# A change to a kernel

A Trainium2 kernel in raw Bass. Each change is traced through the code before it is run; then its result is given, and at the end why.

## The inputs

From the reference program:

~~~python
kernel_name = 'mk_perceiver_d1_seqx_r4_b5f8c8'
~~~

The reference program's inputs, by name, type and shape:

~~~text
x: float32 [64, 32, 256]
ctx_768: float32 [64, 257, 192]
L0_xattn_Wq: float32 [256, 256]
L0_xattn_bq: float32 [256]
L0_xattn_Wk: float32 [192, 256]
L0_xattn_bk: float32 [256]
L0_xattn_Wv: float32 [192, 256]
L0_xattn_bv: float32 [256]
L0_xattn_Wo: float32 [256, 256]
L0_xattn_bo: float32 [256]
L0_attn_W: float32 [256, 256]
L0_attn_proj: float32 [256]
L0_attn_concat_w: float32 [256, 512]
L0_attn_concat_b: float32 [256]
L0_ffn_Wg: float32 [8, 256]
L0_ffn_W1: float32 [8, 1024, 256]
L0_ffn_b1: float32 [8, 1024]
L0_ffn_Wo: float32 [256, 512]
L0_ffn_bo: float32 [256]
~~~

## The kernel

This version passes the check below. Parts that the changes do not touch are left out, as marked.

~~~python
from contextlib import ExitStack
import numpy as np
import concourse.bass as bass
from concourse import mybir
ALU = mybir.AluOpType
ACT = mybir.ActivationFunctionType
AX = mybir.AxisListType
F32 = mybir.dt.float32
F32R = mybir.dt.float32r
F16 = mybir.dt.float16
I32 = mybir.dt.int32
T, NQ, C, CK, NK = 64, 32, 256, 192, 257
NKP = 258
NT = T * NQ
NTILE = NT // 128
# ... lines 16 to 24 left out
C_ID = 0
# ... lines 26 to 56 left out
def build(nc, d, out, vx_d, y_d, g_d):
    ctx = ExitStack()
    with ctx:
        def sem(name):
            return ctx.enter_context(nc.semaphore(name))
        B = [ctx.enter_context(nc.psum_tensor(f"bank{i}", [128, 512], F32)) for i in range(8)]
        top = [0]
        def area(start, end):
            top[0] = [BASE + int(start * KB), BASE + int(end * KB)]
        def put(name, shape, dt=F32):
            size = 2 if dt == F16 else 4
            for n in shape[1:]:
                size *= n
            size = -(-size // 32) * 32
            at, end = top[0]
            assert at + size <= end, (name, at + size - end)
            top[0][0] += size
            return nc.alloc_sbuf_tensor_at(name, shape, dt, offset=at)
        area(0, 27)
        cst = put("cst", [128, C_END])
        xb = put("xb", [128, NTILE, C])
        bcol = put("bcol", [128, 8])
        bcc = put("bcc", [128, 3, C])
# ... lines 80 to 97 left out
        Wo = put("Wo", [128, 2, C])
        WaR = put("WaR", [128, 2, 2, C], F32R)
        WcR = put("WcR", [128, 2, 2, 2 * C], F32R)
        ident = cst[:, C_ID:C_ID + 128]
# ... lines 102 to 167 left out
        wA = put("wA", [128, 2, 2 * C])
        wH = put("wH", [128, 2, 2 * C], F32R)
        wL = put("wL", [128, 2, 2 * C], F32R)
        Wq = put("Wq", [128, 2, C])
        base = put("base", [128, C])
# ... lines 173 to 176 left out
        Mb = put("Mb", [128, 2, C])
# ... lines 178 to 194 left out
        xa = xb
        cf = cst
        gm = cf[:, C_GM:C_GM + 4]
        om = cf[:, C_OM:C_OM + 4]
        pP = [B[2], B[3]]
        pT = [B[4], B[5]]
        pO = [B[6], B[7]]
        NST = 16
        def whalves(n):
            if n == 0:
                return [WaR[:, w, :, :].rearrange("p k n -> p (k n)") for w in range(2)]
            return [WcR[:, w, n - 1, :] for w in range(2)]
        with nc.Block() as block:
            @block.sync
            def _(sp):
# ... lines 210 to 217 left out
                for i, w in enumerate(("Wk", "Wv")):
                    o = i * C
                    sp.dma_start(wA[:, 0, o:o + C], d[w][0:128, :]).then_inc(s_w, 16)
                    sp.dma_start(wA[0:64, 1, o:o + C], d[w][128:192, :]).then_inc(s_w, 16)
                    sp.dma_start(wA[64:128, 1, o:o + C], d[w][128:192, :]).then_inc(s_w, 16)
# ... lines 223 to 235 left out
                sp.dma_start(bcc[:, :, :], bcast(d["brow"], 128)).then_inc(s_w3, 16)
# ... lines 237 to 245 left out
                for w in range(2):
                    sp.dma_start(bass.AP(tensor=vx_d.tensor, offset=w * 4 * T * 260,
# ... lines 248 to 258 left out
                for j in range(2, NPAIR):
# ... lines 260 to 270 left out
                    if j == 22:
                        sp.wait_ge(s_t0, 8)
                        sp.dma_start(xb[0:64, :, :], xbd[0]).then_inc(s_xb, 16)
                        sp.dma_start(xb[64:128, :, :], xbd[1]).then_inc(s_xb, 16)
            @block.gpsimd
            def _(g):
# ... lines 277 to 283 left out
                def rstd(c):
# ... lines 285 to 288 left out
                    g.tensor_tensor(rs[:, k], mv[:, k, 1], epw[:, 0, k], ALU.add).then_inc(s_ep, 1)
# ... lines 290 to 299 left out
                def split(j, n):
# ... lines 301 to 306 left out
                    if n < 2:
                        g.tensor_scalar(hA[:, b, n, :, :], cx[:, b, n, :, :], 1.0, None, ALU.mult).then_inc(s_hi, 1)
# ... lines 309 to 317 left out
                def spread(i):
# ... lines 319 to 322 left out
                    g.tensor_tensor(QH[:, i % 2, :, :].rearrange("p g (h q) -> p g h q", h=4),
                                    qh[:, :, i, :].unsqueeze(2).broadcast_to([128, 4, 4, NQ]),
                                    gm.unsqueeze(1).unsqueeze(3).broadcast_to([128, 4, 4, NQ]), ALU.mult
                                    ).then_inc(s_qb, 1)
                    g.tensor_tensor(QL[:, i % 2, :, :].rearrange("p g (h q) -> p g h q", h=4),
                                    ql[:, :, i, :].unsqueeze(2).broadcast_to([128, 2, 4, NQ]),
                                    gm.unsqueeze(1).unsqueeze(3).broadcast_to([128, 2, 4, NQ]), ALU.mult
# ... lines 330 to 332 left out
                for i in range(T):
# ... lines 334 to 359 left out
                    if 47 <= i < 47 + NTILE:
                        m = i - 47
                        g.tensor_tensor(xb[:, m, :], xb[:, m, :], base[:, :], ALU.add).then_inc(s_xbb, 1)
                        g.wait_ge(s_xbb, m + 1)
            @block.vector
            def _(v):
# ... lines 366 to 372 left out
                def xnorm(c):
                    v.wait_ge(s_mv, 4 * c + 4)
                    v.wait_ge(s_rs, c + 1)
                    for n in range(4 * c, 4 * c + 4):
                        v.tensor_scalar(xa[:, n, :], xa[:, n, :], mv[:, n, 0:1], rs[:, n:n + 1],
                                        ALU.subtract, ALU.mult).then_inc(s_xn, 1)
                def qevac(c):
                    for m in range(2):
# ... lines 381 to 383 left out
                        v.tensor_scalar(qT[:, m, :], pT[m][:, :], bcol[:, m:m + 1], 0.25, ALU.add, ALU.mult
# ... lines 385 to 409 left out
                vs = B[6][0:T, 0:C].rearrange("p (g c) -> p g c", g=4)
# ... lines 411 to 414 left out
                v.tensor_tensor(base[:, :], B[7][:, 0:C], bcc[:, 0, :], ALU.add).then_inc(s_basee, 1)
# ... lines 416 to 421 left out
                def negmax(i, p):
# ... lines 423 to 425 left out
                    v.tensor_scalar(nm[:, i % 2, 2 * p:2 * p + 2], mx[:, i % 2, 2 * p:2 * p + 2], CLAMP, -1.0,
                                    ALU.min, ALU.mult).then_inc(s_nm, 1)
                def klow(i, m):
                    v.wait_ge(s_ke, 4 * i + 2 * m + 2)
                    for gg in range(2):
                        r = slice(64 * gg, 64 * gg + 64)
                        o = slice(64 * (1 - gg), 128 - 64 * gg)
                        v.scalar_tensor_tensor(out=KS[o, i % 2, 2 * m + gg, :], in0=pP[(3 * i + m) % 2][r, 0:NKP],
                                               scalar=bcol[r, 2 + m:3 + m], in1=KS[r, i % 2, 2 * m + gg, :].bitcast(F32),
                                               op0=ALU.add, op1=ALU.subtract).then_inc(s_kl, 1)
# ... lines 436 to 445 left out
                def otsum(i):
                    v.wait_ge(s_ot, i + 1)
                    v.tensor_reduce(OT[:, :, :].rearrange("p m (b t) -> p m b t", t=T)[:, :, :, i],
                                    pO[i % 2][:, 0:C].rearrange("p (m h q) -> p m q h", m=2, h=4), AX.X, ALU.add
# ... lines 450 to 454 left out
                def rmask(i):
                    v.wait_ge(s_rc, i + 1)
                    v.tensor_tensor(rm[:, i % 2, :, :], rc[:, i % 2, :].unsqueeze(2).broadcast_to([128, 4, 4]),
                                    om.unsqueeze(1).broadcast_to([128, 4, 4]), ALU.mult).then_inc(s_rm, 1)
                def norm(i):
                    v.wait_ge(s_rm, i + 1)
                    v.tensor_tensor(Mb[:, i % 2, :].rearrange("p (g h c) -> p g h c", g=4, h=4),
                                    pO[i % 2][:, 0:260].rearrange("p (g c) -> p g c", g=4)[:, :, 0:64]
                                    .rearrange("p g (h c) -> p g h c", h=4),
                                    rm[:, i % 2, :, :].unsqueeze(3).broadcast_to([128, 4, 4, 16]), ALU.mult
# ... lines 465 to 506 left out
            def _(a):
                def qchunk(c):
                    for k in range(2):
# ... lines 510 to 512 left out
                        a.activation(xnT[:, k, :], pT[k][:, :], ACT.Copy).then_inc(s_t0e, 1)
                qchunk(0)
                for j in range(2):
                    a.wait_ge(s_cx[j], 48)
                    for n in range(2):
                        a.activation(hA[:, j, n, :, :], cx[:, j, n, :, :], ACT.Copy).then_inc(s_hi, 1)
# ... lines 519 to 527 left out
                def vevac(i):
# ... lines 529 to 532 left out
                    a.activation(Vs[:, i % 3, :, :, 0:64],
                                 pP[n % 2][:, :].rearrange("p (c g e) -> p c g e", c=2, g=4), ACT.Copy
                                 ).then_inc(s_ve, 1)
                def tevac(i):
# ... lines 537 to 540 left out
                    a.activation(PTt[:, i % 2, :], pP[n % 2][0:96, 384:512], ACT.Copy).then_inc(s_tte, 1)
                def ptevac(i, p):
                    a.wait_ge(s_t, 2 * i + p + 1)
                    a.activation(PT[:, i % 2, p, :, :].rearrange("p a b -> p (a b)"), pT[p][:, :], ACT.Copy
# ... lines 545 to 550 left out
                for i in range(-1, T + 2):
# ... lines 552 to 571 left out
                    if i in (8, 10, 28):
                        n = (8, 10, 28).index(i)
                        a.wait_ge([s_w2, s_w2, s_ws][n], [48, 48, 16][n])
                        a.activation(whalves(n)[0], wA[:, n % 2, :], ACT.Copy).then_inc(s_wsh, 1)
            @block.tensor
            def _(t):
                t.wait_ge(s_c, 48)
                def qturn(c):
                    for k in range(2):
                        if c:
                            t.wait_ge(s_pte[k], 16 * c - 10)
                        for j in range(4 * c, 4 * c + 4):
                            t.wait_ge(s_xn, j + 1)
                            mm = t.transpose(pT[k][:, 128 * (j % 4):128 * (j % 4) + 128], xa[:, j, 128 * k:128 * k + 128],
                                             ident)
# ... lines 587 to 618 left out
                def vproj(i):
                    n = 3 * i + 2
                    wait_pp(n)
                    for c in range(2):
                        for e, (x, w) in enumerate(terms((i // 2) % 2, i % 2)):
                            mm = t.matmul(pP[n % 2][:, C * c:C * c + C], x[:, 128 * c:128 * c + 128], w[:, C:2 * C],
# ... lines 625 to 637 left out
                def transp(i, p):
# ... lines 639 to 647 left out
                    for gg in range(2):
                        for c in range(2):
                            o = 256 * gg + 128 * c
                            mm = t.transpose(pT[p][:, o:o + 128], Pm[:, i % 2, 2 * p + gg, 128 * c:128 * c + 128], ident)
                    mm.then_inc(s_t, 1)
                def tail(i):
# ... lines 654 to 658 left out
                    t.transpose(pP[n % 2][0:96, 384:512], Pt[:, i % 2, :], ident).then_inc(s_tt, 1)
# ... lines 660 to 678 left out
                def gather(i):
                    t.wait_ge(s_m, i + 1)
                    for m in range(2):
                        mm = t.transpose(pO[i % 2][:, 128 * m:128 * m + 128], Mb[:, i % 2, 128 * m:128 * m + 128], ident)
# ... lines 683 to 687 left out
                for k in range(2):
                    K = 128 - 64 * k
                    mm = t.matmul(B[6][0:T, 0:C], c256[0:K, k, :], wA[0:K, k, C:2 * C], start=(k == 0), stop=(k == 1))
                mm.then_inc(s_vx, 1)
                for k in range(2):
                    mm = t.matmul(B[7][:, 0:C], bcol[:, 4 + k:5 + k].broadcast_to([128, 128]), Wo[:, k, :],
# ... lines 694 to 728 left out
        xn = put("xn", [128, 4, C])
        area(155, 207.75)
        stg = put("stg", [128, 3, 1024])
        keep3 = top[0][0]
        XY = put("XY", [128, 2, 4, 512])
# ... lines 734 to 736 left out
        AT = put("AT", [128, 4, 128])
        zs = put("zs", [128, 2, 512])
        yn = put("yn", [128, 4, C])
        gh = put("gh", [128, 2, 512])
        u_y = sem("u_y")
        u_x = sem("u_x")
# ... lines 743 to 746 left out
        u_xn = sem("u_xn")
# ... lines 748 to 760 left out
        u_ate = sem("u_ate")
        u_xy = sem("u_xy")
        u_ye = sem("u_ye")
        u_cb = sem("u_cb")
        u_o = sem("u_o")
        u_z = sem("u_z")
        u_zt = sem("u_zt")
        u_b2 = sem("u_b2")
# ... lines 769 to 772 left out
        f_yn = sem("f_yn")
        f_yd = sem("f_yd")
        f_t = sem("f_t")
        f_hi = sem("f_hi")
        f_g = sem("f_g")
# ... lines 778 to 782 left out
        w_h = sem("w_h")
        w_l = sem("w_l")
# ... lines 785 to 787 left out
        m10 = cst[:, C_M01 + 1:C_M01 + 2]
        uses = [(("y", 0, h), u_x, h + 1) for h in range(2)]
        for k in range(7):
            if 0 <= k - 1 < 4:
                uses += [(("h", k - 1, m), u_he, 2 * (k - 1) + m + 1) for m in range(2)]
            if 0 <= k - 2 < 4:
                uses += [(("at", k - 2), u_ate, k - 1)]
# ... lines 795 to 809 stand in the diff
            return B[place[key] % 8]
        def w1(q, part):
            o = (q // 2) * 4096 + part * 2048 + (q % 2) * 1024
            return W1[:, o:o + 1024]
        def load_piece(sp, q):
            if q >= NW:
                sp.wait_ge(w_l, q - NW + 1)
            sp.dma_start(stg[:, q % NW, :], d["W1T"][q // 2, 128 * (q % 2):128 * (q % 2) + 128, :]
                         ).then_inc(w_d[q % NW], 16)
        def highs(a, q):
            a.wait_ge(w_d[q % NW], 16 * (q // NW + 1))
            if q >= 10:
                a.wait_ge(u_y, 8)
            if q >= 12:
                a.wait_ge(u_xy, 16)
                a.wait_ge(u_b2, 16)
            a.activation(w1(q, 0), stg[:, q % NW, :], ACT.Copy).then_inc(w_h, 1)
# ... lines 827 to 833 stand in the diff
            def _(sp):
                sp.wait_ge(s_ote, T)
                for k in range(7):
                    for q in PIECES[k]:
                        load_piece(sp, q)
                    c = k - 2
                    if 0 <= c < 4:
# ... lines 841 to 847 stand in the diff
            def _(t):
                t.wait_ge(s_ote, T)
                t.wait_ge(s_w2, 48)
                t.wait_ge(s_wsd, 6)
                def take(*key):
                    n = place[key]
                    if n >= 8:
                        _, s, val = uses[n - 8]
                        t.wait_ge(s, val)
                    return B[n % 8]
                def attended(c):
                    for h in range(2):
                        b = take("y", c, h)
                        for jj in range(2):
                            j = 4 * c + 2 * h + jj
                            for m in range(2):
# ... lines 864 to 870 stand in the diff
                        t.wait_ge(u_tl, 2 * c + 2)
                        for m in range(2):
                            b = take("h", c, m)
                            e = 0
# ... lines 875 to 881 left out
                    if 0 <= c < 4:
                        b = take("at", c)
                        t.wait_ge(u_a, 2 * c + 2)
                        for j in range(4):
                            mm = t.transpose(b[:, 128 * j:128 * j + 128], Ab[:, c % 2, j, :], ident)
                        mm.then_inc(u_at, 1)
                    c = k - 1
                    if 0 <= c < 4:
                        b = take("s", c)
# ... lines 891 to 896 left out
                    if 0 <= c < 4:
                        for j in range(4):
                            b = take("xy", c, j)
                            e = 0
                            for h in range(2):
                                s = slice(128 * j, 128 * j + 128)
                                for x, w in ((xTh, 0), (xTh, 1), (xTl, 0)):
# ... lines 904 to 928 stand in the diff
                        t.wait_ge(f_hi, 2 * c + 2)
                        for j in range(4):
                            for h in range(2):
                                mm = t.matmul(b[:, E * j:E * j + E], gh[:, h, 128 * j:128 * j + 128], WgT[:, h, :],
                                              start=(h == 0), stop=(h == 1))
                        mm.then_inc(f_g, 1)
                    if k < 4:
                        for h in range(2):
                            b = take("t", k, h)
                            for j in range(4):
# ... lines 939 to 945 stand in the diff
                cnt = [0]
                def link(ins):
                    cnt[0] += 1
                    ins.then_inc(u_ch, 1)
# ... lines 950 to 952 left out
                def gate(c):
                    k = slice(4 * c, 4 * c + 4)
                    v.wait_ge(f_g, c + 1)
                    v.tensor_copy(gl[:, k, :], bank("g", c)[:, 0:4 * E].rearrange("p (n e) -> p n e", e=E)
                                  ).then_inc(f_gl, 1)
                    v.wait_ge(f_gl, c + 1)
                    link(v.tensor_reduce(gs[:, 0, k], gl[:, k, :], AX.X, ALU.max))
                    v.tensor_tensor(gl[:, k, :], gl[:, k, :], bc(gs[:, 0, k]), ALU.subtract).then_inc(f_gs, 1)
                def choose(c):
                    k = slice(4 * c, 4 * c + 4)
                    v.wait_ge(f_ge, c + 1)
                    link(v.tensor_reduce(gs[:, 1, k], gl[:, k, :], AX.X, ALU.add))
                    link(v.reciprocal(gs[:, 2, k], gs[:, 1, k]))
                    link(v.tensor_tensor(gl[:, k, :], gl[:, k, :], bc(gs[:, 2, k]), ALU.mult))
                    for j in range(4 * c, 4 * c + 4):
                        v.max(g8[:, j, :], gl[:, j, :]).then_inc(f_gt, 1)
                    for j in range(4 * c, 4 * c + 4):
                        v.wait_ge(f_gt, 8 * c + j - 4 * c + 1)
                        v.max_index(gi[:, j, :], g8[:, j, :], gl[:, j, :]).then_inc(f_gt, 1)
                    v.wait_ge(f_gt, 8 * c + 8)
                    link(v.tensor_copy(gs[:, 0:2, k], gi[:, k, 0:2].rearrange("p n a -> p a n")))
                    iot = cst[:, C_IOTA:C_IOTA + 8].unsqueeze(1).broadcast_to([128, 4, E])
                    v.tensor_tensor(oh[:, 0, k, :], iot, bc(gs[:, 0, k]), ALU.is_equal)
                    link(v.tensor_tensor(oh[:, 1, k, :], iot, bc(gs[:, 1, k]), ALU.is_equal))
                    link(v.tensor_tensor(Mk[:, k, :], oh[:, 0, k, :], oh[:, 1, k, :], ALU.add))
                    for j in range(4 * c, 4 * c + 4):
                        link(v.tensor_tensor(cum[:, j + 1, :], cum[:, j, :], Mk[:, j, :], ALU.add))
                    link(v.tensor_tensor(gs[:, 2, k], g8[:, k, 0], g8[:, k, 1], ALU.add))
                    link(v.tensor_scalar(gs[:, 2, k], gs[:, 2, k], 1e-9, None, ALU.add))
                    link(v.reciprocal(gs[:, 3, k], gs[:, 2, k]))
                    link(v.tensor_tensor(cmb[:, :, k], g8[:, k, 0:2].rearrange("p n a -> p a n"),
                                         gs[:, 3, k].unsqueeze(1).broadcast_to([128, 2, 4]), ALU.mult))
# ... lines 985 to 987 left out
                def first(k):
                    for h in range(2):
# ... lines 990 to 992 left out
                        v.tensor_tensor(xb[:, j:j + 2, :], bank("y", k, h)[:, :].rearrange("p (a c) -> p a c", a=2),
                                        xb[:, j:j + 2, :], ALU.add).then_inc(u_x, 1)
                    for j in range(4):
                        v.wait_ge(u_x, 2 * k + j // 2 + 1)
                        v.bn_stats(st[:, 4 * k + j, :], xb[:, 4 * k + j, :]).then_inc(u_st, 1)
# ... lines 998 to 1001 left out
                for k in range(7):
                    if k < 4:
                        v.wait_ge(u_rs, k + 1)
                        if k:
                            v.wait_ge(u_t, 2 * k)
                            v.wait_ge(u_b2, 4 * k)
                        for j in range(4):
# ... lines 1009 to 1019 stand in the diff
                        if c:
                            v.wait_ge(u_a, 2 * c)
                        for h in range(2):
                            r = slice(64 * h, 64 * h + 64)
                            v.tensor_tensor(L[r, :, :],
                                            bank("s", c)[r, :].rearrange("p (j h s) -> p j h s", h=2, s=64)[:, :, h, :],
                                            cst[r, C_MN:C_MN + 64].unsqueeze(1).broadcast_to([64, 4, 64]), ALU.add
# ... lines 1027 to 1031 left out
                    if 0 <= c < 4:
                        v.wait_ge(u_ex, c + 1)
                        link(v.tensor_reduce(sm[:, 1, :], L[:, :, :], AX.X, ALU.add))
                        link(v.reciprocal(sm[:, 2, :], sm[:, 1, :]))
                        v.wait_ge(u_az, 1)
                        for h in range(2):
                            r = slice(64 * h, 64 * h + 64)
                            v.tensor_tensor(Ab[r, c % 2, :, 64 * h:64 * h + 64], L[r, :, :],
                                            sm[r, 2, :].unsqueeze(2).broadcast_to([64, 4, 64]), ALU.mult
                                            ).then_inc(u_a, 1)
                    c = k - 2
                    if 0 <= c < 4:
                        for h in range(2):
                            v.wait_ge(u_o, 2 * c + h + 1)
# ... lines 1046 to 1048 left out
                            v.tensor_tensor(zs[:, h, :].rearrange("p (a c) -> p a c", a=2),
                                            bank("ay", c, h)[:, :].rearrange("p (a c) -> p a c", a=2),
                                            XY[:, c % 2, 2 * h:2 * h + 2, 0:C], ALU.add).then_inc(u_z, 1)
                    c = k - 2
                    if 0 <= c < 4:
                        for h in range(2):
                            v.wait_ge(u_zt, 2 * c + h + 1)
                            v.wait_ge(u_b2, 4 * c + 4)
                            j = 4 * c + 2 * h
                            v.scalar_tensor_tensor(out=xb[:, j:j + 2, :],
                                                   in0=zs[:, h, :].rearrange("p (a c) -> p a c", a=2), scalar=m01,
                                                   in1=xb[:, j:j + 2, :], op0=ALU.mult, op1=ALU.add).then_inc(u_x3, 1)
                        for j in range(4 * c, 4 * c + 4):
                            v.wait_ge(u_x3, j // 2 + 1)
                            v.bn_stats(st[:, j, :], xb[:, j, :]).then_inc(f_st, 1)
# ... lines 1064 to 1076 stand in the diff
                        v.wait_ge(f_rs, c + 1)
                        if c:
                            v.wait_ge(f_t, 2 * c)
                            v.wait_ge(f_yd, 16 * c)
                        for j in range(4):
# ... lines 1082 to 1088 stand in the diff
                g.wait_ge(s_ote, T)
                g.memset(Ab[:, :, :, :], 0.0).then_inc(u_az, 1)
                cnt = [0]
                def rstd(c, ready, done):
                    k = slice(4 * c, 4 * c + 4)
                    g.wait_ge(ready, 4 * c + 4)
                    g.tensor_tensor(rs[:, k], mv[:, k, 1], epw[:, 0, k], ALU.add).then_inc(u_e, 1)
# ... lines 1096 to 1099 left out
                for k in range(7):
                    if 0 <= k - 1 < 4:
                        c = k - 1
                        for j in range(4):
# ... lines 1104 to 1110 stand in the diff
                        rstd(k + 1, u_mv, u_rs)
                    for q in PIECES[k][1:]:
                        lows(g, q)
# ... lines 1114 to 1119 stand in the diff
                        for m in range(2):
                            a.wait_ge(u_h, 2 * c + m + 1)
                            if c:
                                a.wait_ge(u_sc, c)
                            a.activation(hp[:, m, :], bank("h", c, m)[:, :], ACT.Tanh).then_inc(u_he, 1)
                    c = k - 2
                    if 0 <= c < 4:
                        a.wait_ge(u_at, c + 1)
                        if c:
                            a.wait_ge(u_o, 2 * c)
                        a.activation(AT[:, :, :].rearrange("p j n -> p (j n)"), bank("at", c)[:, :], ACT.Copy
                                     ).then_inc(u_ate, 1)
                    c = k - 1
                    if 0 <= c < 4:
                        for j in range(4):
                            a.wait_ge(u_xy, 4 * c + j + 1)
                            if c >= 2:
                                a.wait_ge(u_z, 2 * (c - 1))
                            a.activation(XY[:, c % 2, j, :], bank("xy", c, j)[:, :], ACT.Copy).then_inc(u_ye, 1)
# ... lines 1139 to 1165 stand in the diff
                        highs(a, q)
        area(155, 167)
# ... lines 1168 to 1178 stand in the diff
        th = put("th", [128, E, 16])
# ... lines 1180 to 1185 stand in the diff
        area(22.375, 23.875)
        rq = put("rq", [128, 2, 2, NTILE], I32)
        rf = put("rf", [128, 2, 2, NTILE])
        ew = put("ew", [1, 2, 40], I32)
        i16 = put("i16", [128, 128], F16)
        area(26.3125, 27)
        ti = put("ti", [128, E])
        tj = put("tj", [128, 3, E])
# ... lines 1194 to 1199 stand in the diff
        zT = put("zT", [128, 2, 512])
        fo = put("fo", [128, 4, C])
        r_b = sem("r_b")
        r_p = sem("r_p")
# ... lines 1204 to 1208 left out
        r_i = sem("r_i")
# ... lines 1210 to 1229 left out
        def choice_rows(k):
            return B16[:, NTILE * k:NTILE * k + NTILE, :]
        def tb(i):
            return B[2 + i % 2]
        def ab(i):
            return [(B[4], B[5]), (B[6], B[7]), (B[0], B[1])][i % 3]
        with nc.Block() as block:
            @block.sync
# ... lines 1238 to 1245 stand in the diff
                    sp.dma_start(g_d[128 * i:128 * i + 128, :], gg[:, i % 2, :]).then_inc(e_gd[i % 2], 16)
                od = out.rearrange("t (n b) c -> n b t c", b=2)
                for j in range(NTILE):
                    sp.wait_ge(c_f, j + 1)
                    sp.dma_start(od[j], fo[:, j % 4, :]).then_inc(c_out[j % 4], 16)
                for s in c_out:
# ... lines 1252 to 1258 stand in the diff
                    g.wait_ge(r_B0, k + 1)
# ... lines 1260 to 1265 stand in the diff
                    if i >= 3:
                        g.wait_ge(e_t, i - 2)
                    g.indirect_dma_start(out=Xg[:, i % 3, :], out_offset=None, in_=y_d,
                                         in_offset=bass.IndirectOffsetOnAxis(ap=inv[:, i:i + 1], axis=0)
# ... lines 1270 to 1273 left out
                for j in range(NTILE):
                    if j >= 4:
                        g.wait_ge(c_z, j - 3)
                    for k in range(2):
                        g.indirect_dma_start(out=cg[:, j % 4, k, :], out_offset=None, in_=g_d,
                                             in_offset=bass.IndirectOffsetOnAxis(ap=pi[:, k, j:j + 1], axis=0)
                                             ).then_inc(c_g[j % 4], 16)
            def glu(v, i):
# ... lines 1282 to 1288 left out
                v.tensor_tensor(sg[:, i % 2, :], ab(i)[1][:, :], bf[:, bass.DynSlice(w + 512, 512)], ALU.add
# ... lines 1290 to 1293 left out
                v.tensor_tensor(gg[:, i % 2, :], ab(i)[0][:, :], bf[:, bass.DynSlice(w, 512)], ALU.add
# ... lines 1295 to 1297 left out
                v.tensor_tensor(gg[:, i % 2, :], gg[:, i % 2, :], sg[:, i % 2, :], ALU.mult).then_inc(e_g, 1)
            def final(v, j):
# ... lines 1300 to 1302 left out
                v.tensor_tensor(fo[:, j % 4, :], B[4 + j % 4][:, 0:C], xb[:, j, :], ALU.add).then_inc(c_f, 1)
            @block.vector
            def _(v):
# ... lines 1306 to 1316 left out
                link(v.tensor_reduce(ti[:, :], th[:, :, :], AX.X, ALU.add))
                link(v.tensor_copy(tj[:, 0, :], ti[:, :]))
                a, b = 0, 1
                for s in (1, 2, 4):
                    v.tensor_copy(tj[:, b, 0:s], tj[:, a, 0:s]).then_inc(r_c, 1)
                    cnt[0] += 1
                    link(v.tensor_tensor(tj[:, b, s:E], tj[:, a, s:E], tj[:, a, 0:E - s], ALU.add))
# ... lines 1324 to 1326 left out
                link(v.tensor_scalar(tj[:, 2, :], tj[:, 2, :], 128.0, None, ALU.mult))
                link(v.tensor_tensor(ps[:, :, :], B[0][:, 0:128].rearrange("p (n e) -> p n e", e=E),
                                     tj[:, 2, :].unsqueeze(1).broadcast_to([128, NTILE, E]), ALU.add))
                for k in range(2):
                    link(v.tensor_tensor(oh[:, k, :, :], oh[:, k, :, :], ps[:, :, :], ALU.mult))
                    link(v.tensor_reduce(pf[:, k, :], oh[:, k, :, :], AX.X, ALU.add))
                link(v.tensor_copy(pi[:, :, :], pf[:, :, :]))
                v.tensor_scalar(rq[:, 0, :, :], pi[:, :, :], 127, None, ALU.bitwise_and).then_inc(r_c, 1)
                cnt[0] += 1
# ... lines 1336 to 1342 stand in the diff
                                    ).then_inc(r_B0, 1)
                for n in range(32):
                    k, j = n // NTILE, n % NTILE
                    if n >= 4:
                        v.wait_ge(r_i, n - 3)
                    v.tensor_scalar(A16[:, n % 4, :], i16[:, :], rf[:, 0, k, j:j + 1], None, ALU.is_equal
                                    ).then_inc(r_A, 1)
                link(v.tensor_tensor(te[:, :, :], cst[:, C_I128:C_I128 + 40].unsqueeze(2).broadcast_to([128, 40, E]),
                                     incl.unsqueeze(1).broadcast_to([128, 40, E]), ALU.is_ge))
                link(v.tensor_reduce(tf[:, :], te[:, :, :], AX.X, ALU.add))
# ... lines 1353 to 1359 stand in the diff
                for i in range(NS):
                    v.wait_ge(e_hi, i + 1)
                    v.tensor_tensor(xl[:, i % 2, :, :].rearrange("p k n -> p (k n)"), tb(i)[:, 0:C],
                                    xh[:, i % 2, :, :].rearrange("p k n -> p (k n)").bitcast(F32), ALU.subtract
# ... lines 1364 to 1366 left out
                    if i >= 2 and i - 2 < NTILE:
                        n = i - 2
                        v.scalar_tensor_tensor(out=xb[:, n, :], in0=bcc[:, 2, :], scalar=gs[:, 0, n:n + 1],
                                               in1=xb[:, n, :], op0=ALU.mult, op1=ALU.add).then_inc(r_b3, 1)
                glu(v, NS - 1)
                v.wait_ge(r_b3, NTILE)
                for j in range(NTILE):
# ... lines 1374 to 1376 left out
                    v.tensor_scalar(zc[:, j % 2, :], cg[:, j % 4, 0, :], cmb[:, 0, j:j + 1], None, ALU.mult
                                    ).then_inc(c_m, 1)
                    v.wait_ge(c_m, j + 1)
                    v.scalar_tensor_tensor(out=zc[:, j % 2, :], in0=cg[:, j % 4, 1, :], scalar=cmb[:, 1, j:j + 1],
                                           in1=zc[:, j % 2, :], op0=ALU.mult, op1=ALU.add).then_inc(c_z, 1)
# ... lines 1382 to 1386 left out
            def _(a):
                def high(i):
                    a.wait_ge(e_t, i + 1)
                    if i >= 2:
# ... lines 1391 to 1397 stand in the diff
                    if i + 1 < NS:
                        high(i + 1)
                    a.wait_ge(e_ad, 2 * i + 1)
                    a.activation(sg[:, i % 2, :], sg[:, i % 2, :], ACT.Sigmoid).then_inc(e_sg, 1)
                for j in range(NTILE):
# ... lines 1403 to 1405 left out
                    a.activation(zT[:, j % 2, :], B[j % 2][:, :], ACT.Copy).then_inc(c_te, 1)
            @block.tensor
            def _(t):
# ... lines 1409 to 1415 left out
                for n in range(32):
                    t.wait_ge(r_A, n + 1)
                    t.wait_ge(r_B1, n // NTILE + 1)
                    t.matmul(B[1][:, 0:40], A16[:, n % 4, :], B16[:, n, :], start=(n == 0), stop=(n == 31)
                             ).then_inc(r_i, 1)
                t.wait_ge(r_ew, 2)
                t.wait_ge(w_l, 16)
                t.wait_ge(r_iv, 1)
                def turn(i):
# ... lines 1425 to 1427 left out
                    for k in range(2):
                        mm = t.transpose(tb(i)[:, 128 * k:128 * k + 128], Xg[:, i % 3, 128 * k:128 * k + 128], ident)
                    mm.then_inc(e_t, 1)
                turn(0)
                for i in range(NS):
# ... lines 1433 to 1438 left out
                    for h in (1, 0):
                        o = ab(i)[h][:, :]
                        for k in range(2):
                            for x, part in ((xh, 0), (xh, 1), (xl, 0)):
                                mm = t.matmul(o, x[:, i % 2, k, :],
                                              W1[:, bass.DynSlice(w + (part * 2048 + k * 1024 + 512 * h), 512)],
# ... lines 1445 to 1447 left out
                def back(j):
# ... lines 1449 to 1451 left out
                    for m in range(4):
                        mm = t.transpose(B[j % 2][:, 128 * m:128 * m + 128], zc[:, j % 2, 128 * m:128 * m + 128], ident)
# ... lines 1454 to 1457 left out
                for j in range(NTILE):
                    if j + 1 < NTILE:
                        back(j + 1)
                    t.wait_ge(c_te, j + 1)
                    if j >= 4:
                        t.wait_ge(c_f, j - 3)
                    for m in range(4):
                        mm = t.matmul(B[4 + j % 4][:, 0:C], zT[:, j % 2, 128 * m:128 * m + 128], WoT[:, m, :],
                                      start=(m == 0), stop=(m == 3))
                    mm.then_inc(c_o, 1)
def bcast(ap, n, row=False):
    if row:
        return bass.AP(tensor=ap.tensor, offset=ap.offset, ap=[[0, n]] + list(ap.ap[1:]))
    return bass.AP(tensor=ap.tensor, offset=ap.offset, ap=[[0, n]] + list(ap.ap))
def kernel(**inputs):
    import concourse.bacc as bacc
    from concourse.bass_utils import run_bass_kernel_spmd
    nc = bacc.Bacc("TRN2", target_bir_lowering=False, num_devices=1)
    a = {k: np.asarray(v) for k, v in inputs.items()}
    ctx = a["ctx_768"]
# ... lines 1478 to 1499 left out
    out = nc.dram_tensor("out", [T, NQ, C], F32, kind="ExternalOutput").ap()
    vx_d = nc.dram_tensor("vx_d", [2, 4, T, 260], F32, kind="Internal").ap()
    y_d = nc.dram_tensor("y_d", [NT, C], F32, kind="Internal").ap()
# ... lines 1503 to 1506 left out
~~~

## The check

Each version is built for the chip and then run in the instruction-level simulator with its race detector on. The run must end, and the outputs must be finite and agree with the reference within bounds. A version can fail by a data race, a semaphore race, a deadlock, NaN or inf, wrong values, a read of memory that it has not written, or a refusal by the build. The simulator fills memory that was never written with NaN and refuses most reads of bytes that still belong to an earlier tile.

## Change 1, to the kernel above

~~~diff
--- before.py
+++ after.py
@@ -795,15 +795,16 @@
             if 0 <= k - 1 < 4:
                 uses += [(("s", k - 1), u_l, 2 * (k - 1) + 2)]
                 uses += [(("xy", k - 1, j), u_ye, 4 * (k - 1) + j + 1) for j in range(4)]
-            if 0 <= k - 3 < 4:
-                uses += [(("t3", k - 3, h), f_hi, 2 * (k - 3) + h + 1) for h in range(2)]
-            if 0 <= k - 2 < 4:
-                uses += [(("ay", k - 2, h), u_z, 2 * (k - 2) + h + 1) for h in range(2)]
+            turned = [(("t3", k - 3, h), f_hi, 2 * (k - 3) + h + 1) for h in range(2) if 0 <= k - 3 < 4]
+            summed = [(("ay", k - 2, h), u_z, 2 * (k - 2) + h + 1) for h in range(2) if 0 <= k - 2 < 4]
+            uses += summed + turned if k == 5 else turned + summed
             if 0 <= k - 3 < 4:
                 uses += [(("g", k - 3), f_gl, k - 2)]
+            if k == 0:
+                uses += [(("y", 1, h), u_x, h + 3) for h in range(2)]
             if k < 4:
                 uses += [(("t", k, h), u_tl, 2 * k + h + 1) for h in range(2)]
-            if k + 1 < 4:
+            if 1 <= k < 3:
                 uses += [(("y", k + 1, h), u_x, 2 * k + h + 3) for h in range(2)]
         place = {u[0]: n for n, u in enumerate(uses)}
         def bank(*key):
@@ -827,7 +828,8 @@
         def lows(g, q):
             g.wait_ge(w_h, q + 1)
             g.tensor_tensor(w1(q, 1), stg[:, q % NW, :], w1(q, 0).bitcast(F32), ALU.subtract).then_inc(w_l, 1)
-        PIECES = [[0, 1, 2], [3, 4], [5, 6], [7, 8], [9, 10], [11, 12], [13], [14, 15]]
+        PIECES = [[0, 1, 2], [3, 4], [5, 6], [7, 8], [9], [], []]
+        LATE = [10, 11, 12, 13, 14, 15]
         NW = 3
         with nc.Block() as block:
             @block.sync
@@ -841,7 +843,7 @@
                         sp.wait_ge(f_yn, 4 * c + 4)
                         sp.dma_start(y_d.rearrange("(n p) c -> p n c", p=128)[:, 4 * c:4 * c + 4, :], yn[:, :, :]
                                      ).then_inc(f_yd, 16)
-                for q in PIECES[7]:
+                for q in LATE[:3]:
                     load_piece(sp, q)
                 sp.wait_ge(f_yd, 64)
             @block.tensor
@@ -864,7 +866,29 @@
                                 mm = t.matmul(b[:, C * jj:C * jj + C], OT[:, m, 128 * j:128 * j + 128], Wo[:, m, :],
                                               start=(m == 0), stop=(m == 1))
                         mm.then_inc(u_y, 1)
+                def turned(k):
+                    c = k - 3
+                    if 0 <= c < 4:
+                        for h in range(2):
+                            b = take("t3", c, h)
+                            for j in range(4):
+                                t.wait_ge(f_yn, 4 * c + j + 1)
+                                mm = t.transpose(b[:, 128 * j:128 * j + 128], yn[:, j, 128 * h:128 * h + 128], ident)
+                            mm.then_inc(f_t, 1)
+                def summed(k):
+                    c = k - 2
+                    if 0 <= c < 4:
+                        t.wait_ge(u_ate, c + 1)
+                        t.wait_ge(u_ye, 4 * c + 4)
+                        for h in range(2):
+                            b = take("ay", c, h)
+                            for jj in range(2):
+                                j = 2 * h + jj
+                                mm = t.matmul(b[:, C * jj:C * jj + C], AT[:, j, :], XY[:, c % 2, j, C:2 * C],
+                                              start=True, stop=True)
+                            mm.then_inc(u_o, 1)
                 attended(0)
+                attended(1)
                 for k in range(7):
                     c = k - 1
                     if 0 <= c < 4:
@@ -904,25 +928,8 @@
                                     mm = t.matmul(b[:, :], x[:, h, s], WcR[:, w, h, :], start=(e == 0), stop=(e == 5))
                                     e += 1
                             mm.then_inc(u_xy, 1)
-                    c = k - 3
-                    if 0 <= c < 4:
-                        for h in range(2):
-                            b = take("t3", c, h)
-                            for j in range(4):
-                                t.wait_ge(f_yn, 4 * c + j + 1)
-                                mm = t.transpose(b[:, 128 * j:128 * j + 128], yn[:, j, 128 * h:128 * h + 128], ident)
-                            mm.then_inc(f_t, 1)
-                    c = k - 2
-                    if 0 <= c < 4:
-                        t.wait_ge(u_ate, c + 1)
-                        t.wait_ge(u_ye, 4 * c + 4)
-                        for h in range(2):
-                            b = take("ay", c, h)
-                            for jj in range(2):
-                                j = 2 * h + jj
-                                mm = t.matmul(b[:, C * jj:C * jj + C], AT[:, j, :], XY[:, c % 2, j, C:2 * C],
-                                              start=True, stop=True)
-                            mm.then_inc(u_o, 1)
+                    for step in ((summed, turned) if k == 5 else (turned, summed)):
+                        step(k)
                     c = k - 3
                     if 0 <= c < 4:
                         b = take("g", c)
@@ -939,7 +946,7 @@
                                 t.wait_ge(u_xn, 4 * k + j + 1)
                                 mm = t.transpose(b[:, 128 * j:128 * j + 128], xn[:, j, 128 * h:128 * h + 128], ident)
                             mm.then_inc(u_t, 1)
-                    if k + 1 < 4:
+                    if 1 <= k < 3:
                         attended(k + 1)
             @block.vector
             def _(v):
@@ -1009,11 +1016,6 @@
                             n = 4 * k + j
                             v.tensor_scalar(xn[:, j, :], xb[:, n, :], mv[:, n, 0:1], rs[:, n:n + 1],
                                             ALU.subtract, ALU.mult).then_inc(u_xn, 1)
-                        for j in range(4):
-                            n = 4 * k + j
-                            v.wait_ge(u_xn, n + 1)
-                            v.scalar_tensor_tensor(out=xb[:, n, :], in0=xn[:, j, :], scalar=m10, in1=xb[:, n, :],
-                                                   op0=ALU.mult, op1=ALU.add).then_inc(u_b2, 1)
                     c = k - 1
                     if 0 <= c < 4:
                         v.wait_ge(u_sc, c + 1)
@@ -1064,13 +1066,19 @@
                         for j in range(4 * c, 4 * c + 4):
                             v.wait_ge(f_st, j + 1)
                             v.bn_aggr(mv[:, j, :], st[:, j, :]).then_inc(f_mv, 1)
-                    if 0 <= k - 3 < 4:
+                    if k in (3, 4, 6):
                         gate(k - 3)
                     if k < 4:
                         for h in range(2):
                             v.wait_ge(u_te, 2 * k + h + 1)
                             v.tensor_tensor(xTl[:, h, :], bank("t", k, h)[:, :], xTh[:, h, :].bitcast(F32), ALU.subtract
                                             ).then_inc(u_tl, 1)
+                    if k < 4:
+                        for j in range(4):
+                            n = 4 * k + j
+                            v.wait_ge(u_xn, n + 1)
+                            v.scalar_tensor_tensor(out=xb[:, n, :], in0=xn[:, j, :], scalar=m10, in1=xb[:, n, :],
+                                                   op0=ALU.mult, op1=ALU.add).then_inc(u_b2, 1)
                     if k + 1 < 4:
                         first(k + 1)
                     if 0 <= c < 4:
@@ -1082,7 +1090,10 @@
                             n = 4 * c + j
                             v.tensor_scalar(yn[:, j, :], xb[:, n, :], mv[:, n, 0:1], rs[:, n:n + 1],
                                             ALU.subtract, ALU.mult).then_inc(f_yn, 1)
-                    if 0 <= k - 3 < 4:
+                    if k == 5:
+                        gate(2)
+                        choose(1)
+                    if k in (3, 5, 6):
                         choose(k - 3)
             @block.gpsimd
             def _(g):
@@ -1104,7 +1115,8 @@
                             g.wait_ge(u_ye, 4 * c + j + 1)
                             g.tensor_tensor(XY[:, c % 2, j, 0:C], XY[:, c % 2, j, 0:C], bcc[:, 1, :], ALU.add
                                             ).then_inc(u_cb, 1)
-                    lows(g, PIECES[k][0])
+                    if k < 5:
+                        lows(g, PIECES[k][0])
                     if 0 <= k - 2 < 4:
                         rstd(k - 2, f_mv, f_rs)
                     if k + 1 < 4:
@@ -1114,6 +1126,20 @@
             @block.scalar
             def _(a):
                 a.wait_ge(s_ote, T)
+                def turned(k):
+                    c = k - 3
+                    if 0 <= c < 4:
+                        for h in range(2):
+                            a.wait_ge(f_t, 2 * c + h + 1)
+                            if c:
+                                a.wait_ge(f_g, c)
+                            a.activation(gh[:, h, :], bank("t3", c, h)[:, :], ACT.Copy).then_inc(f_hi, 1)
+                def squashed(k):
+                    c = k - 2
+                    if 0 <= c < 4:
+                        for h in range(2):
+                            a.wait_ge(u_z, 2 * c + h + 1)
+                            a.activation(zs[:, h, :], zs[:, h, :], ACT.Tanh).then_inc(u_zt, 1)
                 for k in range(7):
                     c = k - 1
                     if 0 <= c < 4:
@@ -1139,27 +1165,20 @@
                             if j == 0:
                                 a.wait_ge(u_sub, c + 1)
                                 a.activation(L[:, :, :], L[:, :, :], ACT.Exp).then_inc(u_ex, 1)
-                    c = k - 3
-                    if 0 <= c < 4:
-                        for h in range(2):
-                            a.wait_ge(f_t, 2 * c + h + 1)
-                            if c:
-                                a.wait_ge(f_g, c)
-                            a.activation(gh[:, h, :], bank("t3", c, h)[:, :], ACT.Copy).then_inc(f_hi, 1)
-                    highs(a, PIECES[k][0])
-                    c = k - 2
-                    if 0 <= c < 4:
-                        for h in range(2):
-                            a.wait_ge(u_z, 2 * c + h + 1)
-                            a.activation(zs[:, h, :], zs[:, h, :], ACT.Tanh).then_inc(u_zt, 1)
+                    if k != 5:
+                        turned(k)
+                        if k < 5:
+                            highs(a, PIECES[k][0])
+                    squashed(k)
+                    if k == 5:
+                        turned(k)
                     if k < 4:
                         for h in range(2):
                             a.wait_ge(u_t, 2 * k + h + 1)
                             if k:
                                 a.wait_ge(u_xy, 4 * k)
                             a.activation(xTh[:, h, :], bank("t", k, h)[:, :], ACT.Copy).then_inc(u_te, 1)
-                    c = k - 3
-                    if 0 <= c < 4:
+                    for c in {3: [0], 5: [1, 2], 6: [3]}.get(k, []):
                         a.wait_ge(f_gs, c + 1)
                         a.activation(gl[:, 4 * c:4 * c + 4, :], gl[:, 4 * c:4 * c + 4, :], ACT.Exp).then_inc(f_ge, 1)
                     for q in PIECES[k][1:]:
@@ -1168,11 +1187,7 @@
         Xg = put("Xg", [128, 3, C])
         xh = put("xh", [128, 2, 2, 128], F32R)
         xl = put("xl", [128, 2, 2, 128], F32R)
-        woT_at = top[0][0]
         WoT = put("WoT", [128, 4, C])
-        inv = put("inv", [128, 40], I32)
-        top[0][0] = woT_at
-        B16 = put("B16", [128, 32, 40], F16)
         area(167, 207.75)
         bb = put("bb", [128, E, 1024])
         keep4 = top[0][0]
@@ -1180,6 +1195,7 @@
         ps = put("ps", [128, NTILE, E])
         te = put("te", [128, 40, E])
         A16 = put("A16", [128, 4, 128], F16)
+        B16 = put("B16", [128, 32, 40], F16)
         top[0][0] = keep4
         sg = put("sg", [128, 2, 512])
         gg = put("gg", [128, 2, 512])
@@ -1194,6 +1210,7 @@
         pf = put("pf", [128, 2, NTILE])
         pi = put("pi", [128, 2, NTILE], I32)
         tf = put("tf", [128, 40])
+        inv = put("inv", [128, 40], I32)
         area(27, 60)
         cg = put("cg", [128, 4, 2, 512])
         zc = put("zc", [128, 2, 512])
@@ -1238,8 +1255,9 @@
             def _(sp):
                 for e in range(E):
                     sp.dma_start(bb[:, e, :], bcast(d["b1"][e], 128)).then_inc(w_b[e // 2], 16)
+                    if 1 <= e < 4:
+                        load_piece(sp, LATE[2 + e])
                 sp.wait_ge(w_l, 16)
-                sp.wait_ge(r_i, 32)
                 sp.dma_start(WoT[:, :, :], d["fWoT"].rearrange("(k p) n -> p k n", p=128)).then_inc(w_o, 16)
                 for i in range(NS):
                     sp.wait_ge(e_g, i + 1)
@@ -1252,7 +1270,7 @@
                     sp.wait_ge(s, 64)
             @block.gpsimd
             def _(g):
-                for q in PIECES[7]:
+                for q in LATE[:3]:
                     lows(g, q)
                 g.wait_ge(r_f, 1)
                 for k in range(2):
@@ -1260,6 +1278,8 @@
                     g.tensor_tensor(choice_rows(k), choice_rows(k),
                                     cst[:, C_TOK:C_TOK + NTILE].unsqueeze(2).broadcast_to([128, NTILE, 40]), ALU.mult
                                     ).then_inc(r_B1, 1)
+                for q in LATE[3:]:
+                    lows(g, q)
                 g.wait_ge(r_iv, 1)
                 g.wait_ge(f_yd, 64)
                 for i in range(NS):
@@ -1336,7 +1356,6 @@
                 link(v.tensor_scalar(rq[:, 1, :, :], pi[:, :, :], 7, None, ALU.logical_shift_right))
                 v.tensor_copy(rf[:, :, :, :], rq[:, :, :, :]).then_inc(r_f, 1)
                 v.wait_ge(r_f, 1)
-                v.wait_ge(w_l, 16)
                 for k in range(2):
                     v.tensor_tensor(choice_rows(k), i16[:, 0:40].unsqueeze(1).broadcast_to([128, NTILE, 40]),
                                     rf[:, 1, k, :].unsqueeze(2).broadcast_to([128, NTILE, 40]), ALU.is_equal
@@ -1353,7 +1372,6 @@
                 link(v.tensor_scalar(tf[:, :], tf[:, :], float(E - 1), None, ALU.min))
                 v.tensor_scalar(ew[:, 0, :], tf[0:1, :], 4096.0, None, ALU.mult).then_inc(r_ew, 1)
                 v.tensor_scalar(ew[:, 1, :], tf[0:1, :], 1024.0, None, ALU.mult).then_inc(r_ew, 1)
-                v.wait_ge(w_l, 16)
                 v.wait_ge(r_i, 32)
                 v.tensor_copy(inv[:, :], B[1][:, 0:40]).then_inc(r_iv, 1)
                 link(v.tensor_tensor(gs[:, 0, :], cmb[:, 0, :], cmb[:, 1, :], ALU.add))
@@ -1391,7 +1409,7 @@
                         a.wait_ge(e_h, 2 * (i - 1))
                     a.activation(xh[:, i % 2, :, :].rearrange("p k n -> p (k n)"), tb(i)[:, 0:C], ACT.Copy
                                  ).then_inc(e_hi, 1)
-                for q in PIECES[7]:
+                for q in LATE:
                     highs(a, q)
                 high(0)
                 for i in range(NS):
~~~

### Trace

1. The diff, hunk by hunk.
- `uses`: y(1) moves before t(0). At k=5 the "ay" entries precede the "t3" entries.
- `PIECES`/`LATE`: pieces 10-15 of `W1` now go high/low in the last block.
- sp, second block: its tail loads 10, 11, 12.
- PE: `turned`/`summed` become helpers, `attended(1)` comes early, and k=5 swaps the two helpers.
- Vector: the `m10` update of `xb` (`u_b2`) moves after `xTl`. gate(2) moves after the k=5 `yn`, and choose(1) moves to k=5.
- Pool: lows only for k<5.
- Scalar: turned/squashed order, Exp for c=1 and c=2 both at k=5.
- Layout: `inv` goes after `tf`, `B16` after `A16`.
- sp, last block: loads 13-15 between `bb` DMAs, `wait_ge(r_i, 32)` removed.
- Pool, last block: lows 10-12, the choice rows, lows 13-15.
- Vector, last block: both `wait_ge(w_l, 16)` removed.
- Scalar, last block: highs over all of `LATE`.

2. Space. `area(26.3125, 27)` is 704 bytes. ti 32 + tj 96 + pf 128 + pi 128 + tf 160 + inv 160 = 704, and the assert accepts `at + size <= end`. What the first `area(0, 27)` keeps in those last 160 bytes, if anything, is in left-out lines. `area(167, 207.75)` is 41728 bytes. bb 32768 + th 512 + ps 512 + te 1280 + A16 1024 + B16 2560 = 38656, so it fits.

3. `B16` against `sg`/`gg`. From `keep4`, B16 covers 3328..5888, while sg covers 0..4096 and gg 4096..8192. Could glu overwrite B16 too early? Vector passes `v.wait_ge(r_i, 32)` before glu, and r_i=32 means every PE read of B16 is complete. Closed.

4. PSUM ring. Positions: y0 0-1, y1 2-3, t0 4-5, h0 6-7, s0 8, xy0 9-12, t1 13-14, y2 15-16, and k=2 starts at 17. PE takes in the same order: attended(0), attended(1), t(0), then h, s, xy, t and y2. s0 waits u_x>=1. xy0 j=1,2 (positions 10, 11) wait u_x 3, 4, which first(1) gives after u_tl(0) and the k=0 `u_b2` work. That work needs only `xn`, so there is no cycle.

5. A middle trip, k=3. h2 31-32, at1 33, s2 34, xy2 35-38, t3(0) 39-40, ay1 41-42, g0 43, t(3) 44-45. at1 waits u_z 1, from Vector's k=2 z step, whose input ay0 (25-26) PE issued in k=2. xy2 j=2,3 wait u_x 7, 8 from first(3) at k=2. Closed.

6. k=5: at3 59, ay3 60-61, t3(2) 62-63, g2 64. t3(2) waits f_hi 3, 4, given at Scalar k=4. Vector: z(3), then yn(3) with `f_t` 6 and `f_yd` 48, then gate(2) on f_g 3. Scalar: squashed, turned(5), then Exp on f_gs 2 and 3. Does choose(1) wait for an Exp queued behind gate(2)? Exp(1) needs f_gs 2 from k=4, and Exp(2) needs f_gs 3 from gate(2), which precedes choose(1) on Vector. f_ge reaches 2 and then 3. k=6: t3(3) 65-66 waits u_z 6 and f_gl 2, g3 67 waits u_ate 4, all met. No deadlock.

7. The moved `u_b2`. xn(k+1) waits `u_b2` 4*k+4 before overwriting xn, and z(c) waits 4c+4 two trips later. Both values come from earlier trips. highs with q>=12 now run in the last block, after all sixteen. Closed.

8. Staging. `load_piece(12)` waits w_l 10 and lows(9) is in k=4, so the second block's sp finishes. Pool's lows 10-12 come before its r_f wait and Scalar's highs 10-12 need only loads already issued. Each w_l value also covers Scalar's read, because lows waits `w_h`. No slot has two loads in flight.

9. Removed waits. stg is 155..167 KB: slot 0 is 0..4096, slot 1 4096..8192, slot 2 8192..12288. Overlaid there: Xg 0..3072, xh 3072..5120, xl 5120..7168, WoT 7168..11264. WoT keeps `sp.wait_ge(w_l, 16)`. B16 has left that region, so dropping r_i there is harmless. xh: `high(0)` waits e_t 1, which PE's turn(0) gives after `t.wait_ge(w_l, 16)`. xl follows e_hi. Those three close.

10. Xg. What orders its first DMA after the last staging read? Pool issues lows(15), reading `stg[:, 0, :]` since 15 % 3 = 0, then `g.wait_ge(r_iv, 1)`, `g.wait_ge(f_yd, 64)`, then `indirect_dma_start(out=Xg[:, 0, :]`, which writes bytes 0..1024 of that slot. i=1 and i=2 write 1024..3072 of it, and `if i >= 3` gives them no wait.

11. Does r_iv still imply lows(15)? It used to: Vector waited w_l 16 before `inv`. Now r_iv follows r_i 32, which follows r_A and r_B1, and r_B1 is incremented by Pool before `LATE[3:]`. So r_iv can be up while lows(15) still runs. f_yd is an old DMA count. No w_l wait is left between lows(15) and the DMA.

12. Does Pool queue order close it? The Trainium skill's GPSIMD engine reference says that consecutive Pool instructions are no barrier between the Q7 cores: completion gates only what waits on the semaphore. Its DMA page has a pair of Q7 cores make the descriptors, and does not say that those cores wait while another still reads its share of stg. The printed code elsewhere fences same-engine hazards with semaphores. The piece is a write-after-read on one issuing queue, so a detector that takes earlier reads there as finished would let it go.

13. Other operands. `inv` stays int32 in SBUF, written by Vector before r_iv. Its PSUM source is read by Vector, which is legal. B16 is written by Vector, then Pool, in SBUF.

14. Weighing. Ring, slots, space and k=5 order close. The one open place is Xg slots 0-2 against lows(15) on stg slot 0, left without a w_l edge. The forecast is a data race there, with real doubt about whether same-queue order is accepted.

Verdict before the run: it fails with a data race (chance of passing: 42 in 100).

### Result

The version failed with a data race.

~~~text
RaceCondition: Single-core race (core 0)
WRITE(Xg_11429) without proper synchronization with prior op READ(stg_10072) which is Pool instruction #409, but this WRITE is only synchronized with Pool instructions through #406. The current op is SDMA packets on SWDGE queue 0 (qPoolDynamic) engines 0,1,2,3,4,5,6,7,8,9,10,11,12,13,14,15 (#0 on engine 0).
Prior Instruction I-11606 :  PL TensorTensor wait:S[w_h]>=16 out=[dt.float32r@W1_66_set+31744:[[32768, 128], [1, 1024]]] in=[dt.float32@stg_10072_set:[[3072, 128], [1, 1024]], dt.float32@W1_66_set+29696:[[32768, 128], [1, 1024]]] op=AluOpType.subtract  update:S[w_l]++1
Current Instruction I-11611 :  PL DMACopy out=[dt.float32@Xg_11429_set:[[768, 128], [1, 256]]] in=[dt.float32@y_d_set:[[256, 2048], [1, 256]], dt.int32@inv_11450_set:[[40, 128], [1, 1]], R[Pool_last_index_11609]] queue=qPoolDynamic mode=Copy oob_is_err=True cce_op=AluOpType.bypass single_packet=False ant_dge_precooked=False  update:S[e_x0]+=16
~~~

## Trying a fix

Steps 10 and 11 found it: instruction #409 is `lows(15)`, the READ of `stg_10072`; the WRITE of `Xg_11429` is ordered only through Pool #406. Pool must wait for `w_l` 16 before the first gather, after `LATE[3:]`, leaving the choice rows early.

~~~diff
--- before.py
+++ after.py
@@ -1282,4 +1282,5 @@
                     lows(g, q)
                 g.wait_ge(r_iv, 1)
+                g.wait_ge(w_l, 16)
                 g.wait_ge(f_yd, 64)
                 for i in range(NS):
~~~

`w_l` reaches 16 only when all sixteen lows are complete, so slots 0 to 2 of `Xg` are written after the last reads of `stg`. The wait follows the lows in Pool's own stream, and their loads and highs depend on no gather, so no cycle arises. The remaining doubt is a second fault hidden by this one, likeliest where `inv` now takes the last 160 bytes below 27 KB, whose earlier users, if any, stand in left-out lines. Chance of passing: 87 in 100.

The patched version passed the check.

The pass confirms that the `w_l` wait orders the gathers after the last staging read; the patched version was not run on a chip. It cures the fault and gives up only the overlap of the first gathers with the last `lows`. The cause's "Pool must wait" is too strong: Vector's removed `v.wait_ge(w_l, 16)` before the `inv` copy would also serve. The forecast's doubt about `inv` rested on left-out lines, and no fault showed there.

## Why change 1 failed

The deciding rule comes from the message: Pool queue order does not order a Pool-issued DMA's write after the read of an earlier Pool compute instruction. Before the change, Vector's `v.wait_ge(w_l, 16)` stood before the copy to `inv`, so `r_iv` carried that order to the gathers.

On a chip, the Trainium skill's GPSIMD reference says completion gates only what waits on the semaphore and the Q7 cores may run apart. In the changed kernel no wait guards this pair. Whether the lag outlasts the DMA's start-up is not run.

The trace in hindsight. The forecast of a data race was right. Steps 10 and 11 decided it, and step 9 set the byte overlap. The result settles the doubt in steps 12 and 14: the detector does not take an earlier Pool compute instruction's read as finished when Pool issues a DMA. Step 2 left the last 160 bytes of `area(26.3125, 27)` to left-out lines; the patched version keeps `inv` there and passes.

To carry over. When a removed wait on one engine also fed a semaphore that another engine waits on, trace what that semaphore still implies. Check this above all before a Pool-issued DMA writes bytes that a preceding Pool instruction reads.
